# Own staging tile and semaphore for the last pair's fourth FFN operand group, with the tail steps reordered

A Trainium2 kernel in raw Bass, reviewed for correctness before it was run.

## The reference

~~~python
import numpy as np
import jax
import jax.numpy as jnp
def _softmax(x, axis=-1):
    return jax.nn.softmax(x, axis=axis)
def _gelu(x):
    return jax.nn.gelu(x, approximate=True)
def _silu(x):
    return jax.nn.silu(x)
def _sigmoid(x):
    return jax.nn.sigmoid(x)
def _layernorm(x, axis=-1, eps=1e-05):
    m = jnp.mean(x, axis=axis, keepdims=True)
    v = jnp.var(x, axis=axis, keepdims=True)
    return (x - m) / jnp.sqrt(v + eps)
def _scatter_add(tgt, idx, src, axis=0):
    return tgt.at[idx].add(src)
def _segment_sum(src, seg, n):
    return jax.ops.segment_sum(src, seg, n)
kernel_name = 'mk_flamingo_gated_d1_seqx_r2_0164e8'
def setup_inputs(seed: int=0):
    np.random.seed(seed)
    _w = jnp.asarray
    def _rec_inputs():
        import jax
        import jax.numpy as jnp
        _rk = jax.random.key(seed)
        x = -0.0003929 + 0.9999 * jax.random.normal(jax.random.fold_in(_rk, 1), (4, 2048, 512), jnp.float32)
        _lenS = 2048 - jax.random.randint(jax.random.fold_in(_rk, 7), (4,), 0, max(1, 2048 // 4) + 1, jnp.int32)
        _lenS2 = 77 - jax.random.randint(jax.random.fold_in(_rk, 8), (4,), 0, max(1, 77 // 4) + 1, jnp.int32)
        _ctx_768P = jax.random.normal(jax.random.fold_in(_rk, 11), (4, 16, 384), jnp.float32)
        _ctx_768c = jax.random.dirichlet(jax.random.fold_in(_rk, 511), 0.3 * jnp.ones((16,), jnp.float32), (4, 77))
        _ctx_768t = jnp.einsum('bsk,bkd->bsd', _ctx_768c, _ctx_768P)
        _ctx_768t = _ctx_768t * jax.lax.rsqrt(jnp.mean(jnp.square(_ctx_768t)) + 1e-12) * 0.953939
        ctx_768 = 2.09791e-05 + 1.00001 * (_ctx_768t + 0.3 * jax.random.normal(jax.random.fold_in(_rk, 611), (4, 77, 384), jnp.float32))
        _g = jax.random.normal(jax.random.fold_in(_rk, 9001), (2, 1), jnp.float32)
        _g = jnp.sign(_g) * jnp.maximum(jnp.abs(_g), 1.0) + (_g == 0) * 1.0
        g_xattn = _g[0]
        g_ffn = _g[1]
        return (x, ctx_768, g_xattn, g_ffn)
    x, ctx_768, g_xattn, g_ffn = _rec_inputs()
    def _L0_xattn_setup():
        import jax, jax.numpy as jnp
        import numpy as np
        HEADS = 16
        DIM_HEAD = 64
        SCALE = DIM_HEAD ** (-0.5)
        key = jax.random.key(seed)
        ks = jax.random.split(key, 7)
        B, SQ, SKV, QD, CD, ID = (4, 2048, 512, 512, 384, HEADS * DIM_HEAD)
        s = lambda d: 1.0 / np.sqrt(d)
        return {'x': jax.random.normal(ks[0], (B, SQ, QD), jnp.float32), 'context': jax.random.normal(ks[1], (B, SKV, CD), jnp.float32), 'Wq': jax.random.normal(ks[2], (QD, ID), jnp.float32) * s(QD), 'Wk': jax.random.normal(ks[3], (CD, ID), jnp.float32) * s(CD), 'Wv': jax.random.normal(ks[4], (CD, ID), jnp.float32) * s(CD), 'Wo': jax.random.normal(ks[5], (ID, QD), jnp.float32) * s(ID), 'bo': jnp.zeros((QD,), jnp.float32)}
    _L0_xattn_all = _L0_xattn_setup()
    _L0_xattn_in = {k: v for k, v in _L0_xattn_all.items() if k in ('Wq', 'Wk', 'Wv', 'Wo', 'bo')}
    del _L0_xattn_all
    def _L0_ffn_setup():
        import jax, jax.numpy as jnp
        import numpy as np
        NUM_OPS, B, T, D = (8, 8, 256, 512)
        key = jax.random.key(seed)
        k1, k2, k3, k4 = jax.random.split(key, 4)
        x = jax.random.normal(k1, (B, T, D), dtype=jnp.float32)
        W = jax.random.normal(k2, (NUM_OPS, D, D), dtype=jnp.float32) * 0.02
        b = jnp.zeros((NUM_OPS, D), dtype=jnp.float32)
        logits = 0.001 * jax.random.normal(k3, (NUM_OPS,), dtype=jnp.float32)
        u = jax.random.uniform(k4, (NUM_OPS,), dtype=jnp.float32, minval=1e-06, maxval=1.0 - 1e-06)
        return {'x': x, 'W': W, 'b': b, 'logits': logits, 'u': u}
    _L0_ffn_all = _L0_ffn_setup()
    _L0_ffn_in = {k: v for k, v in _L0_ffn_all.items() if k in ('W', 'b', 'logits', 'u')}
    del _L0_ffn_all
    return {'x': x, 'ctx_768': ctx_768, 'g_xattn': g_xattn, 'g_ffn': g_ffn, 'L0_xattn_Wq': _L0_xattn_in['Wq'], 'L0_xattn_Wk': _L0_xattn_in['Wk'], 'L0_xattn_Wv': _L0_xattn_in['Wv'], 'L0_xattn_Wo': _L0_xattn_in['Wo'], 'L0_xattn_bo': _L0_xattn_in['bo'], 'L0_ffn_W': _L0_ffn_in['W'], 'L0_ffn_b': _L0_ffn_in['b'], 'L0_ffn_logits': _L0_ffn_in['logits'], 'L0_ffn_u': _L0_ffn_in['u']}
def reference(x, ctx_768, g_xattn, g_ffn, L0_xattn_Wq, L0_xattn_Wk, L0_xattn_Wv, L0_xattn_Wo, L0_xattn_bo, L0_ffn_W, L0_ffn_b, L0_ffn_logits, L0_ffn_u):
    import jax
    import jax.numpy as jnp
    def _L0_xattn_ref(x, context, Wq, Wk, Wv, Wo, bo):
        import jax, jax.numpy as jnp
        import numpy as np
        HEADS = 16
        DIM_HEAD = 64
        SCALE = DIM_HEAD ** (-0.5)
        b, sq, _ = x.shape
        def split_heads(t):
            return t.reshape(b, -1, HEADS, DIM_HEAD).transpose(0, 2, 1, 3)
        q = split_heads(x @ Wq)
        k = split_heads(context @ Wk)
        v = split_heads(context @ Wv)
        sim = jnp.einsum('bhid,bhjd->bhij', q, k) * SCALE
        attn = jax.nn.softmax(sim, axis=-1)
        out = jnp.einsum('bhij,bhjd->bhid', attn, v)
        out = out.transpose(0, 2, 1, 3).reshape(b, sq, HEADS * DIM_HEAD)
        return out @ Wo + bo
    def _L0_ffn_ref(x, W, b, logits, u):
        import jax, jax.numpy as jnp
        import numpy as np
        NUM_OPS, B, T, D = (8, 8, 256, 512)
        gumbel = -jnp.log(-jnp.log(u))
        idx = jnp.argmax(jax.nn.log_softmax(logits) + gumbel)
        out = jnp.einsum('btd,de->bte', x, W[idx]) + b[idx]
        return out
    x = x + jnp.tanh(g_xattn[0]) * _L0_xattn_ref(_layernorm(x, axis=-1), ctx_768, L0_xattn_Wq, L0_xattn_Wk, L0_xattn_Wv, L0_xattn_Wo, L0_xattn_bo)
    x = x + jnp.tanh(g_ffn[0]) * _L0_ffn_ref(_layernorm(x, axis=-1), L0_ffn_W, L0_ffn_b, L0_ffn_logits, L0_ffn_u)
    return x
_drawn_inputs = setup_inputs
def setup_inputs(seed=0):
    import zlib
    import numpy as np
    out = dict(_drawn_inputs(seed))
    spreads = {'L0_xattn_bo': (0.0, 0.1), 'L0_ffn_b': (0.0, 0.1)}
    factors = {}
    for name, (base, spread) in spreads.items():
        noise = np.random.default_rng([zlib.crc32(name.encode()), seed]).standard_normal(out[name].shape)
        drawn = base * np.exp(spread * noise) if base else spread * noise
        out[name] = jnp.asarray(drawn.astype(out[name].dtype))
    for name, factor in factors.items():
        out[name] = (out[name] * factor).astype(out[name].dtype)
    return out
~~~

## The kernel before

This version passed the check below.

Parts that the change does not touch are left out, as marked.

~~~python
from contextlib import ExitStack
import concourse.bass as bass
from concourse import mybir
ALU = mybir.AluOpType
ACT = mybir.ActivationFunctionType
AX = mybir.AxisListType
F32 = mybir.dt.float32
F16 = mybir.dt.float16
U32 = mybir.dt.uint32
P = 128
HEADS = 16
DH = 64
EPS = 1e-5
FOLD_BITS = 7
XN_BITS = 8
PROB_BITS = 14
WF_BITS = 12
FLOOR = 1e-15
def flamingo_layer(nc, x, ctx_in, g_xattn, g_ffn, wq, wk, wv, wo, bo, ffn_w, ffn_b, logits, u, out):
    B, SQ, D = x.shape
    _, J, CD = ctx_in.shape
    ID = HEADS * DH
    HJ = HEADS * J
    NOPS = ffn_w.shape[0]
    KT = D // P
    CT = CD // P
    HP = ID // P
    BJ = B * J
    NQ = SQ // P
    NC = -(-HJ // P)
    PW = 2 * J
    CORE = DH
    REST = J - CORE
    MAIN = HEADS * CORE // P
    BODY = (NC - 1) * P
    TAIL = HJ - BODY
    TH = TAIL // 2
    LOW = NC * P
    KEYS = 2 * NC * P
    SIDE = 4 * P
    FOURS = HP // 2
    assert BODY == (MAIN + 1) * P and TAIL % 2 == 0 and TAIL + TH <= P
    HB = 512 // J
    BANKS = [(h, min(h + HB, HEADS)) for h in range(0, HEADS, HB)]
    NT = B * NQ
    RING = 2 * B
    FIRST = 6
    LOOPS = (NT - 2 - FIRST) // RING
    HD = D // 2
    PAIRS = NT // 2 - 1
    PRODUCTS = 7
    assert B == 4 and D == 512 and len(BANKS) == 3 and (NT - 2 - FIRST) % RING == 0
    with ExitStack() as stack:
        def sb(name, shape, dt=F32):
            return stack.enter_context(nc.sbuf_tensor(name, shape, dt))
        def sem(name):
            return stack.enter_context(nc.semaphore(name))
        class Carve:
            def __init__(self, base):
                self.base, self.at = base, 0
            def take(self, words):
                self.at += words
                return self.base[:, self.at - words:self.at]
        A_WORDS = B * HJ
# ... lines 65 to 80 left out
        MAIN_WORDS = B * 2 * MAIN * D // 2
# ... lines 82 to 102 left out
        pT = c.take(KEYS // 2).bitcast(F16).rearrange("p (c n) -> p c n", n=P)
        wf_split = c.take(PRODUCTS * D).bitcast(F16).rearrange("p (m s k n) -> p m s k n", m=PRODUCTS, s=2, k=2)
        x2T_at = c.at
        x2T = c.take(PRODUCTS * HD).bitcast(F16)
        x2s = c.take(D).bitcast(F16)
        room_a = c.take(D)
        room_c = c.take(HD)
        bias = c.take(D)
        assert c.at == 16592
        ident = bias[:, 0:P]
        xT_second = xr[:, RING - 1, :].bitcast(F16).rearrange("p (s k n) -> p s k n", s=2, k=KT)
        pT_last = fold_area[:, 0:KEYS // 2].bitcast(F16).rearrange("p (c n) -> p c n", n=P)
        c = Carve(fold_area)
        c.at = A_WORDS
        lone_stage = [c.take(D).bitcast(F16).rearrange("p (s n) -> p s n", s=2) for _ in range(2)]
        lone_turned = [c.take(D).bitcast(F16).rearrange("p (s j k n) -> p s j k n", s=2, j=2, k=2) for _ in range(2)]
        corner_raw = c.take(D).rearrange("p (k n) -> p k n", k=2)
        corner_split = c.take(D).bitcast(F16).rearrange("p (s k n) -> p s k n", s=2, k=2)
        wf_raw = at(x2T_at, KT * D).rearrange("p (k n) -> p k n", k=KT)
        wf_quarter = [[wf_raw[:, 2 * r:2 * r + 2, n * HD:(n + 1) * HD] for n in range(2)] for r in range(2)]
        wf_sum = [room.rearrange("p (k n) -> p k n", k=2) for room in (xr[:, RING - 2, :], xr[:, RING - 1, :], room_b)]
        c = Carve(work)
        c.at = folds
        kT = c.take(HP * BJ).rearrange("p (h n) -> p h n", h=HP)
        wqT = c.take(HP * D).rearrange("p (h n) -> p h n", h=HP)
        k_stage = [c.take(2 * BJ).rearrange("p (e n) -> p e n", e=2),
                   at(D + HP * BJ, 2 * BJ).rearrange("p (e n) -> p e n", e=2)]
        assert c.at <= x2T_at and D + HP * BJ + 2 * BJ <= RING * D
        free = x2T_at + KT * D
        v_stage = [at(start, 2 * D).rearrange("p (e n) -> p e n", e=2) for start in (x2T_at, free)]
        side_stage = [at(start, B * HEADS * REST).rearrange("p (b n) -> p b n", b=B) for start in (x2T_at + 2 * D, free)]
# ... lines 134 to 139 left out
        VV, WO, KK, WQ, WF = range(5)
        FROM = [0, 6, 11, 16, 19]
        PARTS = [5, 4, 4, 2, 1]
# ... lines 143 to 157 left out
        banks = stack.enter_context(nc.psum_tensor("banks", [P, 8, 512], F32))
        S_BANKS = 4
# ... lines 160 to 192 left out
            sem("x_stats"), sem("x_var"), sem("ve1_ready"), sem("x_rstd"), sem("xn_ready"))
        x_hi, x_lo, xT_turned = sem("x_hi"), sem("x_lo"), sem("xT_turned")
        s_done, mx_ready, nmx_ready, exp_done = sem("s_done"), sem("mx_ready"), sem("nmx_ready"), sem("exp_done")
        rsum_ready, p_ready, p_hi, p_lo, pT_turned, pad_zeroed = (
            sem("rsum_ready"), sem("p_ready"), sem("p_hi"), sem("p_lo"), sem("pT_turned"), sem("pad_zeroed"))
        p_tail, pT_parts = sem("p_tail"), [sem(f"pT_part{i}") for i in range(3)]
        o_done, x2_ready, x2_stats, x2_var, ve2_ready, x2_rstd, x2n_ready, x2b_ready = (
            sem("o_done"), sem("x2_ready"), sem("x2_stats"), sem("x2_var"), sem("ve2_ready"), sem("x2_rstd"), sem("x2n_ready"), sem("x2b_ready"))
        x2_summed, x2_hi, x2_lo, x2T_turned = sem("x2_summed"), sem("x2_hi"), sem("x2_lo"), sem("x2T_turned")
        f_done, f_added, out_ready = sem("f_done"), sem("f_added"), sem("out_ready")
        x2_lone_hi, x2_lone_lo, f_lone = sem("x2_lone_hi"), sem("x2_lone_lo"), sem("f_lone")
        x2T_high, x2T_low = ([sem(f"{w}{n}") for n in range(2)] for w in ("x2T_high", "x2T_low"))
        corner_loaded, corner_hi, corner_lo = sem("corner_loaded"), sem("corner_hi"), sem("corner_lo")
        block = stack.enter_context(nc.Block())
        def tile(o, m, lag):
            return o + (m + lag) // RING, (m + lag) % RING
        def valid(o):
            return not isinstance(o, int) or 0 <= o < NT // RING
        def nth(o, m, per=1):
            return o * (RING * per) + m * per
        def nth_pair(o, m, per=1):
            return o * (RING // 2 * per) + m // 2 * per
        def number(o, m):
            return o * RING + m if isinstance(o, int) else None
        def is_tile(o, m, *n):
            return number(o, m) in n
        def positive(o, m, back):
            return not isinstance(o, int) or o * RING + m - back >= 0
        def paired(o, m):
            return not isinstance(o, int) or 0 <= o * RING + m < 2 * PAIRS
        def rows_of(o, m):
            return m % B, bass.ds((o * 2 + m // B) * P, P)
        GROUPS = 4
        def group_place(g):
            start = 2 * g * 2 * HD
            count = 1 if g == 3 else 2
            return x2T[:, start:start + count * 2 * HD].rearrange("p (s j k n) -> p s j k n", s=2, j=count, k=2)
        def group_stage(g):
            return x2s[:, 0:2 * (HD if g == 3 else D)].rearrange("p (s n) -> p s n", s=2)
        def operand(i):
            g, j = ((0, 0), (0, 1), (2, 0), (1, 0), (3, 0), (1, 1), (2, 1))[i]
            return group_place(g)[:, :, j]
        def lone_bank(n, half):
            return banks[:, 2 * (n - 2 * PAIRS) + half, 0:HD]
        AS_LOADED, AS_SUMMED = (0, 1, 6), (4, 3, 2, 5)
        def xn_place(o, m):
            return room_b if is_tile(o, m, 0, 1) else xn_late
        def xT_place(o, m):
            return xT_second if is_tile(o, m, 1) else xT
        PIECES = [(0, 2), (2, 3)]
        EARLY = BANKS[1][1] * CORE // P
# ... lines 244 to 260 left out
        UNITS = KT * HP
        VALUES = B * FOURS
        ROUND = [0, 4, 6, 2]
        STAGED_VALUES = [3, 6, 9, 12, 14]
        STAGED_KEYS = [3, 7, 11, 15, 19, 23, 25]
        V_PIECES = [(0, 2), (2, 4), (4, 8)]
        V_GROUPS = [(0, 2), (2, 4), (4, 6), (6, 7), (7, 8)]
        PROJECT, REMAINDER, VALUE, SPREAD, TURN, KEY, PASS = range(7)
        VISITS = [(PROJECT, 0), (PROJECT, 1), (PROJECT, 2), (REMAINDER, 0), (VALUE, 0), (PROJECT, 3), (REMAINDER, 1), (VALUE, 1),
# ... lines 270 to 284 left out
        LAST_FOLDED = (1, 2, 3, 0)
# ... lines 286 to 299 left out
        def pair_banks(first):
            return banks[:, first:first + 2, 0:BJ].rearrange("p e (b j) -> p e b j", b=B)
        def pair_of_stage(stage):
            return stage.rearrange("p e (b j) -> p e b j", b=B)
        def pair_of_heads(k, s, h):
# ... lines 305 to 316 left out
        def by_rest(ap):
            return ap.rearrange("p (h n) -> p h n", n=REST)
        def low(lo, value, scale, hi):
            return nc.vector.scalar_tensor_tensor(out=lo, in0=value, scalar=scale, in1=hi, op0=ALU.mult, op1=ALU.subtract)
        @block.sync
        def _(sp):
# ... lines 323 to 325 left out
            sp.dma_start(pick[0:1, 8:8 + NOPS], u.rearrange("(a n) -> a n", a=1)).then_inc(small_loaded, 16)
            sp.dma_start(room_b, bo.rearrange("(a n) -> a n", a=1).to_broadcast([P, D])).then_inc(bo_loaded, 16)
            for n in range(4):
                rows = slice(n * HP // 4, (n + 1) * HP // 4)
# ... lines 330 to 343 left out
            def turn_x(o1, m1):
                due(x_lo, nth(o1, m1) + 1)
                if positive(o1, m1, 1) and not is_tile(o1, m1, 1):
                    due(s_done, nth(o1, m1, len(BANKS)))
                sp.dma_start_transpose(xT_place(o1, m1).rearrange("p s k n -> p (s k) n"),
                                       xs.rearrange("p s n -> p (s n)")).then_inc(xT_turned, 16)
            def load_x(ol, ml):
                if positive(ol, ml, RING):
                    sp.wait_ge(out_stored[ml], nth(ol, 0, 16) // RING if isinstance(ol, int) else ol * 16)
                if is_tile(ol, ml, RING - 1):
                    sp.wait_ge(xT_turned, 32)
                batch, rows = rows_of(ol, ml)
                sp.dma_start(xr[:, ml, :], x[batch, rows, :]).then_inc(x_loaded[ml], 16)
            def turn_group(g):
                sp.dma_start_transpose(group_place(g).rearrange("p s j k n -> p (s j k) n"),
                                       group_stage(g).rearrange("p s n -> p (s n)")).then_inc(x2T_turned, 16)
            sp.wait_ge(pads_set, 1)
            for t in range(KT):
                sp.wait_ge(side_lo, 4 * (t + 1))
                sp.dma_start_transpose(vw_side[:, t].rearrange("p b c n -> p (b c) n"),
                                       sides[:, t].rearrange("p b n -> p (b n)")).then_inc(side_turned, 16)
            sp.wait_ge(bo_ready, 3)
            sp.wait_ge(side_turned, 16 * KT)
            for b in range(B):
                for s in range(2):
                    sp.dma_start(vw_side[TAIL + TH:TAIL + TH + 1, :, b, 2 * s + 1, :],
                                 bo_split[0:1, s, :].rearrange("p (t n) -> p t n", t=KT)).then_inc(bo_set, 16)
            sp.wait_ge(v_folded, 4 * VALUES)
# ... lines 372 to 379 left out
            def step(o, m):
                o1, m1 = tile(o, m, 1)
                if m % 2 == 0:
# ... lines 383 to 386 left out
                    if valid(pair[0]) and paired(*pair):
                        due(x2_lo, nth_pair(*pair, GROUPS) + 3)
                        if positive(*pair, 2):
                            due(f_done, nth_pair(*pair, PRODUCTS))
                        turn_group(2)
                    for lag in (2, 3):
                        ol, ml = tile(o, m, lag)
                        if valid(ol):
                            load_x(ol, ml)
                    if valid(o1) and not is_tile(o, m, 0):
                        turn_x(o1, m1)
                    if is_tile(o, m, NT):
                        turn_lone(NT - 2)
                    if valid(pair[0]) and paired(*pair):
                        due(x2_lo, nth_pair(*pair, GROUPS) + 4)
                        turn_group(3)
                else:
                    pair = tile(o, m, -3)
                    if valid(pair[0]) and paired(*pair):
                        due(x2_lo, nth_pair(*pair, GROUPS) + 1)
                        if positive(*pair, 2):
                            due(f_done, nth_pair(*pair, PRODUCTS) - PRODUCTS + 2)
                        turn_group(0)
                    if valid(o1):
                        turn_x(o1, m1)
                    if valid(pair[0]) and paired(*pair):
                        due(x2_lo, nth_pair(*pair, GROUPS) + 2)
                        if positive(*pair, 2):
                            due(f_done, nth_pair(*pair, PRODUCTS) - PRODUCTS + 6)
                        turn_group(1)
                if is_tile(o, m, NT - 1):
                    sp.wait_ge(s_done, len(BANKS) * NT)
                    sp.dma_start(corner_raw, ffn_w[bass.ds(op, 1), 0:HD, HD:D].rearrange("o (k p) n -> p (o k) n", p=P)).then_inc(corner_loaded, 16)
                if valid(o):
                    turned = probs_place(o, m)
# ... lines 422 to 446 left out
            def store_pair(o, m):
                sp.wait_ge(f_added, nth_pair(o, m, PRODUCTS) + PRODUCTS)
                for half in range(2):
                    batch, rows = rows_of(o, m + half)
                    sp.dma_start(out[batch, rows, :], xr[:, m + half, :]).then_inc(out_stored[m + half], 16)
            def turn_lone(n):
                place, stage = lone_turned[n - 2 * PAIRS], lone_stage[n - 2 * PAIRS]
                due(x2_lone_hi, n - 2 * PAIRS + 1)
                sp.dma_start_transpose(place[:, 0].rearrange("p j k n -> p (j k) n"), stage[:, 0, :]).then_inc(x2T_high[n - 2 * PAIRS], 16)
                due(x2_lone_lo, n - 2 * PAIRS + 1)
                sp.dma_start_transpose(place[:, 1].rearrange("p j k n -> p (j k) n"), stage[:, 1, :]).then_inc(x2T_low[n - 2 * PAIRS], 16)
            def store_lone(n):
                o, m = tile(0, 0, n)
# ... lines 460 to 472 left out
        def _(pool):
# ... lines 474 to 493 left out
            def side_split(t):
                value, side = side_stage[t % 2], sides[:, t]
                pool.wait_ge(side_staged, 2 * (t + 1))
                nc.gpsimd.tensor_copy(side[:, :, 0:P + TAIL], value).then_inc(side_hi, 1)
                pool.wait_ge(side_hi, t + 1)
                nc.gpsimd.tensor_tensor(side[:, :, 2 * P:3 * P], value[:, :, 0:P], side[:, :, 0:P], ALU.subtract).then_inc(side_lo, 1)
                for n, at in enumerate((P + TAIL, 3 * P + TAIL)):
                    half = slice(P + n * TH, P + (n + 1) * TH)
                    nc.gpsimd.tensor_tensor(side[:, :, at:at + TH], value[:, :, half], side[:, :, half], ALU.subtract).then_inc(side_lo, 1)
                nc.gpsimd.tensor_copy(side[:, :, 3 * P:3 * P + TAIL], side[:, :, P:P + TAIL]).then_inc(side_lo, 1)
            def value_split(n):
                m = staged_before(n)
                value = v_stage[m % 2]
                pool.wait_ge(v_staged, m + 1)
                nc.gpsimd.tensor_copy(value_chunks(n, 0), value).then_inc(v_stage_hi, 1)
                pool.wait_ge(v_stage_hi, m + 1)
                nc.gpsimd.tensor_tensor(value_chunks(n, 1), value, value_chunks(n, 0), ALU.subtract).then_inc(v_stage_lo, 1)
            def key_split(v):
                k, h = key_unit(v)
                n = key_staged_before(v)
                value = pair_of_stage(k_stage[n % 2])
                pool.wait_ge(k_staged, n + 1)
                nc.gpsimd.tensor_copy(pair_of_heads(k, 0, h), value).then_inc(k_stage_hi, 1)
                pool.wait_ge(k_stage_hi, n + 1)
                nc.gpsimd.tensor_tensor(pair_of_heads(k, 1, h), value, pair_of_heads(k, 0, h), ALU.subtract).then_inc(k_stage_lo, 1)
            for kind, n in VISITS:
                if kind == REMAINDER:
# ... lines 521 to 547 left out
            def step(o, m):
# ... lines 549 to 557 left out
                if valid(o2) and m % 2 == 1 and paired(o2, m2):
                    pair = nth_pair(o2, m2, GROUPS)
                    left, right = slice(0, HD), slice(HD, D)
                    if positive(o2, m2, 2):
                        pool.wait_ge(x2_lo, pair)
                    nc.gpsimd.tensor_tensor(room_c, room_b[:, left], room_b[:, right], ALU.add).then_inc(x2_summed, 1)
                    pool.wait_ge(x2_summed, pair + 1)
                    nc.gpsimd.tensor_tensor(room_b[:, left], room_a[:, left], room_b[:, left], ALU.subtract).then_inc(x2_summed, 1)
                    pool.wait_ge(x2_summed, pair + 2)
                    pool.wait_ge(x2_lo, pair + 1)
                    nc.gpsimd.tensor_tensor(room_a[:, left], room_c, room_a[:, left], ALU.subtract).then_inc(x2_summed, 1)
                    pool.wait_ge(x2_summed, pair + 3)
                    nc.gpsimd.tensor_tensor(room_a[:, right], room_a[:, right], room_a[:, left], ALU.subtract).then_inc(x2_summed, 1)
                if valid(o2):
                    if is_tile(o2, m2, 0):
# ... lines 573 to 582 left out
        def _(act):
# ... lines 584 to 596 left out
            act.wait_ge(pick_step, 5)
            nc.scalar.activation(pick[0:1, 48:56], pick[0:1, 40:48], ACT.Ln, scale=-1.0).then_inc(pick_step, 1)
            act.wait_ge(gates_loaded, 32)
            nc.scalar.activation(gates, gate_in, ACT.Tanh).then_inc(gate_ready, 1)
            def x_normalized(o1, m1):
                act.wait_ge(x_rstd, nth(o1, m1, 2) + 2)
                if not is_tile(o1, m1, 0, 1):
                    act.wait_ge(xT_turned, nth(o1, m1, 16))
                    act.wait_ge(p_lo, nth(o1, m1, 4) - 4)
                nc.scalar.activation(xn_place(o1, m1), xr[:, m1, :], ACT.Identity, bias=nm1, scale=rstd1).then_inc(xn_ready, 1)
            def x_high(o1, m1):
                act.wait_ge(xn_ready, nth(o1, m1) + 1)
                if positive(o1, m1, 1):
                    act.wait_ge(xT_turned, nth(o1, m1, 16))
                nc.scalar.activation(xs[:, 0, :], xn_place(o1, m1), ACT.Copy, scale=2.0 ** XN_BITS).then_inc(x_hi, 1)
            for h0, h1 in V_GROUPS:
                act.wait_ge(v_done, h1)
# ... lines 614 to 620 left out
            act.wait_ge(v_copied, len(V_GROUPS))
            nc.scalar.activation(vT[:, 5:HP, :], vT[:, 5:HP, :], ACT.Copy, scale=scale_v).then_inc(v_scaled_end, 1)
            def side_copied(t):
                act.wait_ge(side_done, 2 * (t + 1))
# ... lines 625 to 628 left out
                for e in range(2):
                    place = side_stage[t % 2].rearrange("p b (i e m) -> p b i e m", i=FOURS, e=2)[:, :, :, e, :]
                    value = banks[:, pair_of(REMAINDER, t) + e, 0:B * HP * REST].rearrange("p (b i m) -> p b i m", b=B, i=FOURS)
                    nc.scalar.copy(place, value).then_inc(side_staged, 1)
            def value_high(n):
                first = pair_of(VALUE, n)
# ... lines 635 to 657 left out
            def copy_q(n):
                first = pair_of(TURN, n)
                act.wait_ge(wqT_done, 2 * n + 2)
                act.wait_ge(scale_q_ready, 1)
                nc.scalar.activation(wqT[:, 2 * n:2 * n + 2, :], banks[:, first:first + 2, :], ACT.Copy, scale=scale_q).then_inc(wqT_copied[n % 2], 1)
            for kind, n in VISITS:
                if kind == PROJECT and n > 0:
# ... lines 665 to 678 left out
            def exponentials(o, m, k):
# ... lines 680 to 684 left out
                for h in range(h0, h1):
                    nc.scalar.activation(probs_of(h, h + 1), s_bank(m, k)[:, (h - h0) * J:(h - h0 + 1) * J], ACT.Exp,
                                         bias=nmx[:, h:h + 1], scale=exp_scale, accum_out=sums[:, h:h + 1]).then_inc(exp_done, 1)
            def probs_high(o, m, n):
                h0, h1 = heads_of(PIECES[n])
                act.wait_ge(p_ready, nth(o, m, 2) + n + 1)
                if not positive(o, m, 1):
                    act.wait_ge(pad_zeroed, 2)
                elif n == 0:
                    act.wait_ge(pT_turned, nth(o, m, 16))
                    if is_tile(o, m, 1):
                        for part_turned in pT_parts:
                            act.wait_ge(part_turned, 16)
                values = by_head(probs_of(h0, h1))
                nc.scalar.activation(by_core(ps[:, h0 * CORE:h1 * CORE]), values[:, :, 0:CORE], ACT.Copy,
                                     scale=2.0 ** PROB_BITS).then_inc(p_hi, 1)
                nc.scalar.activation(by_rest(ps[:, MAIN * P + h0 * REST:MAIN * P + h1 * REST]), values[:, :, CORE:J], ACT.Copy,
                                     scale=2.0 ** PROB_BITS).then_inc(p_hi, 1)
            def group_high(g, value):
                nc.scalar.activation(group_stage(g)[:, 0, :], value, ACT.Copy, scale=2.0 ** XN_BITS).then_inc(x2_hi, 1)
            def group_high_of(o, m, g):
                if positive(o, m, 2) or g > 0:
                    act.wait_ge(x2T_turned, nth_pair(o, m, 16 * GROUPS) + 16 * g)
                if g == 0:
                    act.wait_ge(x2n_ready, nth(o, m) + 1)
                    if is_tile(o, m, 0):
                        act.wait_ge(wf_lo, PRODUCTS)
                    group_high(0, room_a)
                elif g == 1:
                    act.wait_ge(x2n_ready, nth(o, m) + 2)
                    act.wait_ge(x2_summed, nth_pair(o, m, GROUPS) + 2)
                    group_high(1, room_b)
                elif g == 2:
                    act.wait_ge(x2_summed, nth_pair(o, m, GROUPS) + 4)
                    group_high(2, room_a)
                else:
                    group_high(3, room_c)
            def lone_high(n):
                act.wait_ge(x2n_ready, n + 1)
                nc.scalar.activation(lone_stage[n - 2 * PAIRS][:, 0, :], room_b if n % 2 else room_a, ACT.Copy,
                                     scale=2.0 ** XN_BITS).then_inc(x2_lone_hi, 1)
            def corner_high():
                act.wait_ge(corner_loaded, 16)
                nc.scalar.activation(corner_split[:, 0], corner_raw, ACT.Copy, scale=scale_f).then_inc(corner_hi, 1)
            def weights_high(places):
                (b11, b12), (b21, b22) = wf_quarter
                t1, t2, t4 = wf_sum
                act.wait_ge(scale_f_ready, 1)
                act.wait_ge(wf_again, 16)
                for i in places:
                    if i == 4:
                        act.wait_ge(wf_summed, 4)
                    part = (b11, b21, t2, b12, t1, t4, b22)[i]
                    nc.scalar.activation(wf_split[:, i, 0], part, ACT.Copy, scale=scale_f).then_inc(wf_hi, 1)
            def step(o, m):
                o1, m1 = tile(o, m, 1)
# ... lines 741 to 747 left out
                if grouped:
                    group_high_of(*pair, 2 if m % 2 == 0 else 0)
                if valid(o):
                    exponentials(o, m, 0)
                    exponentials(o, m, 1)
                if is_tile(o, m, 2):
                    act.wait_ge(bias_loaded, 16)
                    act.wait_ge(gate_ready, 1)
                    nc.scalar.activation(bias, bias, ACT.Copy, scale=gates[:, 1:2]).then_inc(bias_ready, 1)
                if grouped:
                    if is_tile(o, m, NT):
                        corner_high()
                        lone_high(NT - 2)
                    group_high_of(*pair, 3 if m % 2 == 0 else 1)
                if valid(o):
                    exponentials(o, m, 2)
                    probs_high(o, m, 0)
                    probs_high(o, m, 1)
                    act.wait_ge(p_hi, nth(o, m, 4) + 4)
                    nc.scalar.copy(ps.rearrange("p (s n) -> p s n", s=2)[:, :, HJ:HJ + TH],
                                   ps[:, BODY:HJ].rearrange("p (s n) -> p s n", s=2)).then_inc(p_tail, 1)
                if is_tile(o, m, 0):
                    weights_high(AS_LOADED)
                if is_tile(o, m, 1):
                    weights_high(AS_SUMMED)
            steps(act, step)
        @block.vector
        def _(dve):
# ... lines 776 to 806 left out
            def x_low(o1, m1):
                dve.wait_ge(x_hi, nth(o1, m1) + 1)
                low(xs[:, 1, :], xn_place(o1, m1), 2.0 ** XN_BITS, xs[:, 0, :]).then_inc(x_lo, 1)
            def value_part(n):
                dve.wait_ge(v_copied, n + 1)
# ... lines 812 to 820 left out
            dve.wait_ge(bo_loaded, 16)
            nc.vector.tensor_reduce(bo_scale, room_b, AX.X, ALU.max, apply_absolute_value=True).then_inc(bo_parts, 1)
            dve.wait_ge(bo_parts, 1)
            nc.vector.tensor_scalar(bo_scale, bo_scale, FLOOR, None, ALU.max).then_inc(bo_parts, 1)
# ... lines 825 to 883 left out
            key_part(1)
            nc.vector.tensor_scalar(room_b, room_b, scale_v, None, ALU.mult).then_inc(bo_ready, 1)
            dve.wait_ge(bo_ready, 1)
            nc.vector.tensor_copy(bo_split[0:1, 0, :], room_b[0:1, :]).then_inc(bo_ready, 1)
            dve.wait_ge(bo_ready, 2)
            nc.vector.tensor_tensor(bo_split[0:1, 1, :], room_b[0:1, :], bo_split[0:1, 0, :], ALU.subtract).then_inc(bo_ready, 1)
            for kind, n in VISITS:
                if kind == VALUE:
# ... lines 892 to 927 left out
            NB = len(BANKS)
# ... lines 929 to 941 left out
            def probs_low(o, m, n):
# ... lines 943 to 946 left out
                cols = slice(h0 * CORE, h1 * CORE)
                low(by_core(lo[:, cols]), values[:, :, 0:CORE], 2.0 ** PROB_BITS, by_core(hi[:, cols])).then_inc(p_lo, 1)
                cols = slice(MAIN * P + h0 * REST, MAIN * P + h1 * REST)
                low(by_rest(lo[:, cols]), values[:, :, CORE:J], 2.0 ** PROB_BITS, by_rest(hi[:, cols])).then_inc(p_lo, 1)
            def attention_sum(o, m):
                dve.wait_ge(o_done, nth(o, m) + 1)
                if not positive(o, m, 1):
                    dve.wait_ge(o_scale_ready, 2)
                nc.vector.scalar_tensor_tensor(out=xr[:, m, :], in0=o_ps, scalar=o_scale, in1=xr[:, m, :],
                                               op0=ALU.mult, op1=ALU.add).then_inc(x2_ready, 1)
                dve.wait_ge(x2_ready, nth(o, m) + 1)
                nc.vector.bn_stats(bn2, xr[:, m, :]).then_inc(x2_stats, 1)
            def x2_variance(o, m):
                nc.vector.bn_aggr(mv2, bn2).then_inc(x2_var, 1)
            def x2_normalized(o, m):
                dve.wait_ge(x2_rstd, nth(o, m) + 1)
                if m % 2 == 1 and not positive(o, m, 2):
                    dve.wait_ge(wf_lo, PRODUCTS)
                elif positive(o, m, 2):
                    dve.wait_ge(x2_lo, nth_pair(o, m, GROUPS) - (1 if m % 2 == 0 else 2))
                nc.vector.tensor_scalar(room_b if m % 2 else room_a, xr[:, m, :], mv2[:, 0:1], rstd2, ALU.subtract, ALU.mult).then_inc(x2n_ready, 1)
            def group_low(g, value):
                low(group_stage(g)[:, 1, :], value, 2.0 ** XN_BITS, group_stage(g)[:, 0, :]).then_inc(x2_lo, 1)
            def group_low_of(o, m, g):
                dve.wait_ge(x2_hi, nth_pair(o, m, GROUPS) + g + 1)
                group_low(g, (room_a, room_b, room_a, room_c)[g])
            def lone_low(n):
                dve.wait_ge(x2_lone_hi, n - 2 * PAIRS + 1)
                low(lone_stage[n - 2 * PAIRS][:, 1, :], room_b if n % 2 else room_a, 2.0 ** XN_BITS,
                    lone_stage[n - 2 * PAIRS][:, 0, :]).then_inc(x2_lone_lo, 1)
            def corner_low():
                dve.wait_ge(corner_hi, 1)
                nc.vector.scalar_tensor_tensor(out=corner_split[:, 1], in0=corner_raw, scalar=scale_f, in1=corner_split[:, 0],
                                               op0=ALU.mult, op1=ALU.subtract).then_inc(corner_lo, 1)
            def added(o, m, i):
                part = (chain, side_sum, chain, cross, chain, cross, chain)[i]
                ends = is_tile(o, m, NT - 4)
                done = ((3, 1, 4, 2, 5, 6, 7) if ends else (1, 2, 3, 4, 5, 6, 7))[i]
                tile_half = (0, 0, 1, 1, 1, 1, 0)[i]
                cols = (slice(0, HD), slice(0, HD), slice(0, HD), slice(HD, D), slice(HD, D), slice(0, HD), slice(HD, D))[i]
                half = xr[:, m + tile_half, cols]
                dve.wait_ge(f_done, nth_pair(o, m, PRODUCTS) + done)
                if i == 0:
                    dve.wait_ge(x2b_ready, nth(o, m) + 2)
                    if not positive(o, m, 2):
                        dve.wait_ge(f_scale_ready, 1)
                if i in (1, 5):
                    dve.wait_ge(f_added, nth_pair(o, m, PRODUCTS) + i + (0 if i == 1 else -1 if ends else -2))
                if i == 4:
                    dve.wait_ge(f_added, nth_pair(o, m, PRODUCTS) + i)
                nc.vector.scalar_tensor_tensor(out=half, in0=part, scalar=f_scale, in1=half, op0=ALU.mult, op1=ALU.add).then_inc(f_added, 1)
            def lone_output(n, half):
# ... lines 999 to 1009 left out
                    dve.wait_ge(wf_hi, highs + n + 1)
                    nc.vector.scalar_tensor_tensor(out=wf_split[:, i, 1], in0=part, scalar=scale_f, in1=wf_split[:, i, 0],
                                                   op0=ALU.mult, op1=ALU.subtract).then_inc(wf_lo, 1)
            def last_steps():
                pair, left, last = tile(0, 0, NT - 4), tile(0, 0, NT - 2), tile(0, 0, NT - 1)
                added(*tile(0, 0, NT - 6), 6)
                dve.wait_ge(x2_stats, NT - 1)
                x2_variance(*left)
                group_low_of(*pair, 2)
                x2_normalized(*left)
                corner_low()
                lone_low(NT - 2)
                for i in (0, 1, 3):
                    added(*pair, i)
                group_low_of(*pair, 3)
                attention_sum(*last)
                dve.wait_ge(x2_stats, NT)
                x2_variance(*last)
                added(*pair, 2)
                x2_normalized(*last)
                lone_low(NT - 1)
                added(*pair, 4)
                lone_output(NT - 2, 0)
                lone_output(NT - 2, 1)
                added(*pair, 5)
                added(*pair, 6)
                lone_output(NT - 1, 0)
# ... lines 1037 to 1101 left out
        def _(pe):
            def split_products(ps, lhs, rhs, first, last, onto=False):
                for n, (l, r) in enumerate(((0, 0), (0, 1), (1, 0))):
                    mm = nc.tensor.matmul(ps, lhs(l), rhs(r), start=first and n == 0, stop=last and n == 2, skip_group_check=onto)
# ... lines 1106 to 1294 left out
            def product(o, m, i):
                pair = nth_pair(o, m, PRODUCTS)
                place = (chain, side_sum, chain, cross, chain, cross, chain)[i]
                start = i in (0, 1, 3)
                ends = is_tile(o, m, NT - 4)
                if ends and i in (1, 3):
                    pe.wait_ge(f_added, pair - PRODUCTS + 6)
                    pe.wait_ge(x2T_turned, nth_pair(o, m, 16 * GROUPS) + (16 if i == 1 else 32))
                if i == 0:
                    if not positive(o, m, 2):
                        pe.wait_ge(wf_lo, PRODUCTS)
                    else:
                        pe.wait_ge(f_added, pair)
                    pe.wait_ge(x2T_turned, nth_pair(o, m, 16 * GROUPS) + 16)
                if i == 2:
                    pe.wait_ge(x2T_turned, nth_pair(o, m, 16 * GROUPS) + 48)
                if i == 4:
                    pe.wait_ge(x2T_turned, nth_pair(o, m, 16 * GROUPS) + 64)
                if i in (2, 4, 5, 6):
                    pe.wait_ge(f_added, pair + {2: 1, 4: 4 if ends else 3, 5: 4, 6: 5}[i])
                x2 = operand(i)
                for k in range(2):
                    mm = split_products(place, lambda s: x2[:, s, k, :], lambda s: wf_split[:, i, s, k, :], start and k == 0, k == 1, i in (2, 4, 5, 6))
                mm.then_inc(f_done, 1)
            def lone(n):
                turned = lone_turned[n - 2 * PAIRS]
                if n == NT - 2:
                    pe.wait_ge(exp_done, HEADS * NT)
                    pe.wait_ge(corner_lo, 1)
                for s in range(2):
# ... lines 1325 to 1367 left out
_INS = ["x", "ctx_768", "g_xattn", "g_ffn", "L0_xattn_Wq", "L0_xattn_Wk", "L0_xattn_Wv", "L0_xattn_Wo", "L0_xattn_bo",
        "L0_ffn_W", "L0_ffn_b", "L0_ffn_logits", "L0_ffn_u"]
def kernel(**inputs):
# ... lines 1371 to 1376 left out
    for name in _INS:
        a = np.ascontiguousarray(inputs[name])
        arrays[f"in_{name}"] = a
        args.append(nc.dram_tensor(f"in_{name}", a.shape, mb.dt.from_np(a.dtype), kind="ExternalInput").ap())
    shape = inputs["x"].shape
    args.append(nc.dram_tensor("out_0", shape, mb.dt.float32, kind="ExternalOutput").ap())
# ... lines 1383 to 1386 left out
~~~

## The change

The FFN on each pair of row tiles feeds its seven products from four operand groups. All four share the fp16 staging tile `x2s`, so each group must wait until the previous transpose has read it. For the last pair, the fourth group gets its own staging space in the retired part of `fold_area` and its own completion semaphore. It can then be split and queued without waiting for the third group's transpose. ScalarE and VectorE also produce this group earlier in the tail, so the last products can start sooner.

~~~diff
--- before.py
+++ after.py
@@ -117,8 +117,9 @@
         lone_stage = [c.take(D).bitcast(F16).rearrange("p (s n) -> p s n", s=2) for _ in range(2)]
         lone_turned = [c.take(D).bitcast(F16).rearrange("p (s j k n) -> p s j k n", s=2, j=2, k=2) for _ in range(2)]
         corner_raw = c.take(D).rearrange("p (k n) -> p k n", k=2)
         corner_split = c.take(D).bitcast(F16).rearrange("p (s k n) -> p s k n", s=2, k=2)
+        last_group = c.take(HD).bitcast(F16).rearrange("p (s n) -> p s n", s=2)
         wf_raw = at(x2T_at, KT * D).rearrange("p (k n) -> p k n", k=KT)
         wf_quarter = [[wf_raw[:, 2 * r:2 * r + 2, n * HD:(n + 1) * HD] for n in range(2)] for r in range(2)]
         wf_sum = [room.rearrange("p (k n) -> p k n", k=2) for room in (xr[:, RING - 2, :], xr[:, RING - 1, :], room_b)]
         c = Carve(work)
@@ -201,8 +202,9 @@
         x2_summed, x2_hi, x2_lo, x2T_turned = sem("x2_summed"), sem("x2_hi"), sem("x2_lo"), sem("x2T_turned")
         f_done, f_added, out_ready = sem("f_done"), sem("f_added"), sem("out_ready")
         x2_lone_hi, x2_lone_lo, f_lone = sem("x2_lone_hi"), sem("x2_lone_lo"), sem("f_lone")
         x2T_high, x2T_low = ([sem(f"{w}{n}") for n in range(2)] for w in ("x2T_high", "x2T_low"))
+        last_turned = sem("last_turned")
         corner_loaded, corner_hi, corner_lo = sem("corner_loaded"), sem("corner_hi"), sem("corner_lo")
         block = stack.enter_context(nc.Block())
         def tile(o, m, lag):
             return o + (m + lag) // RING, (m + lag) % RING
@@ -226,9 +228,11 @@
         def group_place(g):
             start = 2 * g * 2 * HD
             count = 1 if g == 3 else 2
             return x2T[:, start:start + count * 2 * HD].rearrange("p (s j k n) -> p s j k n", s=2, j=count, k=2)
-        def group_stage(g):
+        def group_stage(g, last=False):
+            if last:
+                return last_group
             return x2s[:, 0:2 * (HD if g == 3 else D)].rearrange("p (s n) -> p s n", s=2)
         def operand(i):
             g, j = ((0, 0), (0, 1), (2, 0), (1, 0), (3, 0), (1, 1), (2, 1))[i]
             return group_place(g)[:, :, j]
@@ -353,11 +357,11 @@
                 if is_tile(ol, ml, RING - 1):
                     sp.wait_ge(xT_turned, 32)
                 batch, rows = rows_of(ol, ml)
                 sp.dma_start(xr[:, ml, :], x[batch, rows, :]).then_inc(x_loaded[ml], 16)
-            def turn_group(g):
+            def turn_group(g, last=False):
                 sp.dma_start_transpose(group_place(g).rearrange("p s j k n -> p (s j k) n"),
-                                       group_stage(g).rearrange("p s n -> p (s n)")).then_inc(x2T_turned, 16)
+                                       group_stage(g, last).rearrange("p s n -> p (s n)")).then_inc(last_turned if last else x2T_turned, 16)
             sp.wait_ge(pads_set, 1)
             for t in range(KT):
                 sp.wait_ge(side_lo, 4 * (t + 1))
                 sp.dma_start_transpose(vw_side[:, t].rearrange("p b c n -> p (b c) n"),
@@ -398,9 +402,9 @@
                     if is_tile(o, m, NT):
                         turn_lone(NT - 2)
                     if valid(pair[0]) and paired(*pair):
                         due(x2_lo, nth_pair(*pair, GROUPS) + 4)
-                        turn_group(3)
+                        turn_group(3, is_tile(o, m, NT))
                 else:
                     pair = tile(o, m, -3)
                     if valid(pair[0]) and paired(*pair):
                         due(x2_lo, nth_pair(*pair, GROUPS) + 1)
@@ -699,12 +703,13 @@
                 nc.scalar.activation(by_core(ps[:, h0 * CORE:h1 * CORE]), values[:, :, 0:CORE], ACT.Copy,
                                      scale=2.0 ** PROB_BITS).then_inc(p_hi, 1)
                 nc.scalar.activation(by_rest(ps[:, MAIN * P + h0 * REST:MAIN * P + h1 * REST]), values[:, :, CORE:J], ACT.Copy,
                                      scale=2.0 ** PROB_BITS).then_inc(p_hi, 1)
-            def group_high(g, value):
-                nc.scalar.activation(group_stage(g)[:, 0, :], value, ACT.Copy, scale=2.0 ** XN_BITS).then_inc(x2_hi, 1)
+            def group_high(g, value, last=False):
+                nc.scalar.activation(group_stage(g, last)[:, 0, :], value, ACT.Copy, scale=2.0 ** XN_BITS).then_inc(x2_hi, 1)
             def group_high_of(o, m, g):
-                if positive(o, m, 2) or g > 0:
+                last = g == 3 and is_tile(o, m, NT - 4)
+                if (positive(o, m, 2) or g > 0) and not last:
                     act.wait_ge(x2T_turned, nth_pair(o, m, 16 * GROUPS) + 16 * g)
                 if g == 0:
                     act.wait_ge(x2n_ready, nth(o, m) + 1)
                     if is_tile(o, m, 0):
@@ -717,9 +722,9 @@
                 elif g == 2:
                     act.wait_ge(x2_summed, nth_pair(o, m, GROUPS) + 4)
                     group_high(2, room_a)
                 else:
-                    group_high(3, room_c)
+                    group_high(3, room_c, last)
             def lone_high(n):
                 act.wait_ge(x2n_ready, n + 1)
                 nc.scalar.activation(lone_stage[n - 2 * PAIRS][:, 0, :], room_b if n % 2 else room_a, ACT.Copy,
                                      scale=2.0 ** XN_BITS).then_inc(x2_lone_hi, 1)
@@ -756,10 +761,11 @@
                     nc.scalar.activation(bias, bias, ACT.Copy, scale=gates[:, 1:2]).then_inc(bias_ready, 1)
                 if grouped:
                     if is_tile(o, m, NT):
                         corner_high()
+                    group_high_of(*pair, 3 if m % 2 == 0 else 1)
+                    if is_tile(o, m, NT):
                         lone_high(NT - 2)
-                    group_high_of(*pair, 3 if m % 2 == 0 else 1)
                 if valid(o):
                     exponentials(o, m, 2)
                     probs_high(o, m, 0)
                     probs_high(o, m, 1)
@@ -964,13 +970,14 @@
                     dve.wait_ge(wf_lo, PRODUCTS)
                 elif positive(o, m, 2):
                     dve.wait_ge(x2_lo, nth_pair(o, m, GROUPS) - (1 if m % 2 == 0 else 2))
                 nc.vector.tensor_scalar(room_b if m % 2 else room_a, xr[:, m, :], mv2[:, 0:1], rstd2, ALU.subtract, ALU.mult).then_inc(x2n_ready, 1)
-            def group_low(g, value):
-                low(group_stage(g)[:, 1, :], value, 2.0 ** XN_BITS, group_stage(g)[:, 0, :]).then_inc(x2_lo, 1)
+            def group_low(g, value, last=False):
+                stage = group_stage(g, last)
+                low(stage[:, 1, :], value, 2.0 ** XN_BITS, stage[:, 0, :]).then_inc(x2_lo, 1)
             def group_low_of(o, m, g):
                 dve.wait_ge(x2_hi, nth_pair(o, m, GROUPS) + g + 1)
-                group_low(g, (room_a, room_b, room_a, room_c)[g])
+                group_low(g, (room_a, room_b, room_a, room_c)[g], g == 3 and is_tile(o, m, NT - 4))
             def lone_low(n):
                 dve.wait_ge(x2_lone_hi, n - 2 * PAIRS + 1)
                 low(lone_stage[n - 2 * PAIRS][:, 1, :], room_b if n % 2 else room_a, 2.0 ** XN_BITS,
                     lone_stage[n - 2 * PAIRS][:, 0, :]).then_inc(x2_lone_lo, 1)
@@ -1018,11 +1025,11 @@
                 group_low_of(*pair, 2)
                 x2_normalized(*left)
                 corner_low()
                 lone_low(NT - 2)
+                group_low_of(*pair, 3)
                 for i in (0, 1, 3):
                     added(*pair, i)
-                group_low_of(*pair, 3)
                 attention_sum(*last)
                 dve.wait_ge(x2_stats, NT)
                 x2_variance(*last)
                 added(*pair, 2)
@@ -1308,9 +1315,12 @@
                     pe.wait_ge(x2T_turned, nth_pair(o, m, 16 * GROUPS) + 16)
                 if i == 2:
                     pe.wait_ge(x2T_turned, nth_pair(o, m, 16 * GROUPS) + 48)
                 if i == 4:
-                    pe.wait_ge(x2T_turned, nth_pair(o, m, 16 * GROUPS) + 64)
+                    if ends:
+                        pe.wait_ge(last_turned, 16)
+                    else:
+                        pe.wait_ge(x2T_turned, nth_pair(o, m, 16 * GROUPS) + 64)
                 if i in (2, 4, 5, 6):
                     pe.wait_ge(f_added, pair + {2: 1, 4: 4 if ends else 3, 5: 4, 6: 5}[i])
                 x2 = operand(i)
                 for k in range(2):
~~~

## The check

The check is the build for the chip, then a run in the instruction-level simulator with its race detector on. The run must end, and the outputs must be finite and agree with the reference within bounds. The ways it can end:

A. it passes
B. a data race: two accesses to the same memory (SBUF, PSUM or DRAM) that nothing orders, a PSUM bank conflict among them
C. a semaphore race: a wait that different increments can meet, or an increment or clear that is not ordered with a wait and can change what the wait sees
D. deadlock or hang: instructions wait on each other for ever, whether the build finds the cycle, the simulator stops, or the run times out
E. NaN or inf turns up in an output or on the way
F. wrong values: finite, but they differ from the reference by more than the check allows
G. a read of memory that was never written or still holds another tile's data, or an access out of bounds
H. the build refuses the kernel: no space, an operand or instruction that the hardware rules do not allow, or a check of the builder such as low-precision accumulation
I. the chip stops the program with an error

## The review, before the run

Numbers used: NT = 64, RING = 8, PAIRS = 31, GROUPS = 4, HD = 256, A_WORDS = 4928. The last pair is tiles 60 and 61, pair index 30. Its groups 2 and 3 are handled in step 64.

**Space and bounds of `last_group`.** The carve starts at 4928. The lone tiles take 2048 words and the corner 1024, so `last_group` covers words 8000–8256 of `fold_area`. `pT_last` ends at 1280. The size of `fold_area` is not shown. A split-fp16 score operand needs 4 × 4928 words, and even its second 4928-word chunk ends at 9856. The view is 512 fp16 as `s=2, n=256`, the same shape as `group_stage(3)`. Its offset of 32000 bytes is a multiple of 32.

**Old contents of that space.** The score matmuls read it. SP waits `s_done, len(BANKS) * NT` before loading `corner_raw`. ACT waits `corner_loaded` in `corner_high()`, which still precedes `group_high_of(*pair, 3 ...)`. VectorE writes its half only after `x2_hi`. Both writes are therefore ordered after the last read.

**Writers and reader of `last_group`.**
- ACT's group 3 write raises `x2_hi` to 124.
- `group_low_of` waits for 4·30+3+1 = 124, writes the low half and raises `x2_lo` to 124.
- SP's `due(x2_lo, ... + 4)` waits for 124 before `turn_group(3, is_tile(o, m, NT))`.
- Nothing writes the tile again.

**Agreement of the selectors.** SP tests step 64. ACT, VectorE and PE test tile 60. `tile(8, 0, -4)` is (7, 4), which is number 60. Inside the register loops `number` returns None, so the old path stays.

**The dropped wait.** ACT no longer waits `x2T_turned` ≥ 1968 before group 3. That wait protected `x2s`, which this group no longer touches. `room_c` is ready because group 2 already waited `x2_summed` +4 on the same engine. No later pair rewrites `room_c`.

**Semaphore counts.** `x2T_turned` now ends at 1920+48 = 1968. Product 2 needs exactly 1968. Products 1, 3 and 0 need 1936, 1952 and 1936. The only visible wait for 1984 was product 4, which now takes `last_turned` ≥ 16 from its single DMA. The separate semaphore matters because groups 2 and 3 may now be in flight together, and a shared count could be met by a mixture of their increments.

**Products 5 and 6.** They add no transpose wait. In the ending order 1, 3, 0, 2, 4, 5, 6, product 2 has already waited for groups 0 to 2, so operands (1,1) and (2,1) are present.

**Destination reuse.** `group_place(3)` was last read by product 4 of the previous pair. SP waits `f_done` ≥ 210 before `turn_group(2)`, and group 3 follows in SP's order.

**Order and deadlock.**
- ACT runs group 2, corner, group 3, then lone 62.
- VectorE runs low 2, normalise 62, corner low, lone low 62, low 3, then the additions.
- SP turns group 2, lone 62, then group 3.
- `lone_low` waits for `lone_high`, which now sits behind group 3 high. That needs only `x2_summed` and the corner, both independent of later VectorE work.
- Group 3 low needs no product, so moving it ahead of additions 0, 1 and 3 adds no cycle.
- `x2_normalized(62)` needs `x2_lo` ≥ 123, and tile 63 needs 122. Neither depends on group 3's new place.

**Transposes and numerics.** All transposes stay on SP's queue, so they form one stream. The DMA chapter of the Trainium skill forbids concurrent transposes on different streams. Scales, splits and product order are unchanged.

**Least trusted place.** The unseen size of `fold_area` comes first, followed by a possible unseen wait for the old 1984 total on `x2T_turned`. The layout argument and the visible tail make both unlikely.

Chances: A 0.89, B 0.04, C 0.01, D 0.03, E 0.003, F 0.01, G 0.007, H 0.01, I 0.00.

Forecast: A.

## The result

The version passed the check. It also gave the right result on a Trainium2 chip.

## An earlier try

An earlier version of this change failed with a semaphore race:

~~~text
SemaphoreRace: SP (I-697) increments semaphore 240:x2T_turned from 1968 to 1984 and is not ordered after PE (I-5650)'s wait for it >= 1968, which can be met by SP (I-688) (incremented it to 1968) and also by this update: on hardware the wait may pass after either.
~~~

From that version to this one:

~~~diff
--- before.py
+++ after.py
@@ -197,18 +197,19 @@
         rsum_ready, p_ready, p_hi, p_lo, pT_turned, pad_zeroed = (
             sem("rsum_ready"), sem("p_ready"), sem("p_hi"), sem("p_lo"), sem("pT_turned"), sem("pad_zeroed"))
         p_tail, pT_parts = sem("p_tail"), [sem(f"pT_part{i}") for i in range(3)]
         o_done, x2_ready, x2_stats, x2_var, ve2_ready, x2_rstd, x2n_ready, x2b_ready = (
             sem("o_done"), sem("x2_ready"), sem("x2_stats"), sem("x2_var"), sem("ve2_ready"), sem("x2_rstd"), sem("x2n_ready"), sem("x2b_ready"))
         x2_summed, x2_hi, x2_lo, x2T_turned = sem("x2_summed"), sem("x2_hi"), sem("x2_lo"), sem("x2T_turned")
         f_done, f_added, out_ready = sem("f_done"), sem("f_added"), sem("out_ready")
         x2_lone_hi, x2_lone_lo, f_lone = sem("x2_lone_hi"), sem("x2_lone_lo"), sem("f_lone")
         x2T_high, x2T_low = ([sem(f"{w}{n}") for n in range(2)] for w in ("x2T_high", "x2T_low"))
+        last_turned = sem("last_turned")
         corner_loaded, corner_hi, corner_lo = sem("corner_loaded"), sem("corner_hi"), sem("corner_lo")
         block = stack.enter_context(nc.Block())
         def tile(o, m, lag):
             return o + (m + lag) // RING, (m + lag) % RING
         def valid(o):
             return not isinstance(o, int) or 0 <= o < NT // RING
         def nth(o, m, per=1):
             return o * (RING * per) + m * per
         def nth_pair(o, m, per=1):
@@ -353,19 +354,19 @@
             def load_x(ol, ml):
                 if positive(ol, ml, RING):
                     sp.wait_ge(out_stored[ml], nth(ol, 0, 16) // RING if isinstance(ol, int) else ol * 16)
                 if is_tile(ol, ml, RING - 1):
                     sp.wait_ge(xT_turned, 32)
                 batch, rows = rows_of(ol, ml)
                 sp.dma_start(xr[:, ml, :], x[batch, rows, :]).then_inc(x_loaded[ml], 16)
             def turn_group(g, last=False):
                 sp.dma_start_transpose(group_place(g).rearrange("p s j k n -> p (s j k) n"),
-                                       group_stage(g, last).rearrange("p s n -> p (s n)")).then_inc(x2T_turned, 16)
+                                       group_stage(g, last).rearrange("p s n -> p (s n)")).then_inc(last_turned if last else x2T_turned, 16)
             sp.wait_ge(pads_set, 1)
             for t in range(KT):
                 sp.wait_ge(side_lo, 4 * (t + 1))
                 sp.dma_start_transpose(vw_side[:, t].rearrange("p b c n -> p (b c) n"),
                                        sides[:, t].rearrange("p b n -> p (b n)")).then_inc(side_turned, 16)
             sp.wait_ge(bo_ready, 3)
             sp.wait_ge(side_turned, 16 * KT)
             for b in range(B):
                 for s in range(2):
@@ -1309,19 +1310,22 @@
                 if i == 0:
                     if not positive(o, m, 2):
                         pe.wait_ge(wf_lo, PRODUCTS)
                     else:
                         pe.wait_ge(f_added, pair)
                     pe.wait_ge(x2T_turned, nth_pair(o, m, 16 * GROUPS) + 16)
                 if i == 2:
                     pe.wait_ge(x2T_turned, nth_pair(o, m, 16 * GROUPS) + 48)
                 if i == 4:
-                    pe.wait_ge(x2T_turned, nth_pair(o, m, 16 * GROUPS) + 64)
+                    if ends:
+                        pe.wait_ge(last_turned, 16)
+                    else:
+                        pe.wait_ge(x2T_turned, nth_pair(o, m, 16 * GROUPS) + 64)
                 if i in (2, 4, 5, 6):
                     pe.wait_ge(f_added, pair + {2: 1, 4: 4 if ends else 3, 5: 4, 6: 5}[i])
                 x2 = operand(i)
                 for k in range(2):
                     mm = split_products(place, lambda s: x2[:, s, k, :], lambda s: wf_split[:, i, s, k, :], start and k == 0, k == 1, i in (2, 4, 5, 6))
                 mm.then_inc(f_done, 1)
             def lone(n):
                 turned = lone_turned[n - 2 * PAIRS]
                 if n == NT - 2:
~~~

## Which parts matter

Each of these was run through the same check:

- the change without its part at lines 357 to 402 (from `def turn_group(g):`) of the kernel before: failed with a semaphore race ("SemaphoreRace: SP (I-697) increments semaphore 240:x2T_turned from 1968 to 1984 and is not ordered after PE (I-5650)'s wait for it >= 1968, which can be met by SP (I-688) (incremented it to 1968) and also by this update: on hardware the wait may pass after either.")
- the change without its part at lines 703 to 721 (from `def group_high(g, value):`) of the kernel before: passed the check
- the change without its part at lines 1022 to 1312 (from `for i in (0, 1, 3):`) of the kernel before: deadlocked ("DeadlockException: Deadlock detected! / simulate(): machine quiescent with 5 timeline(s) still parked — deadlock: /   core 0 I-3585: parked on SemWait { wait: SyncWait { sync_type: semaphore, id: 241, ant_name: Some("f_done"), wait_mode: sem_ge_imm, wait_value: Some(215), wait_reg: None }, receive_overhead_ns: 11 }")

## Why

The change drops one wait, and the separate tile and semaphore go with that. In the kernel before, ScalarE waited `act.wait_ge(x2T_turned, nth_pair(o, m, 16 * GROUPS) + 16 * g)` before writing group 3. For the last pair (tiles 60 and 61, pair 30) that is 30·64 + 48 = 1968. It kept `x2s` from being overwritten while group 2 was being transposed. It also meant that the transpose of group 3 started only after all increments of group 2's had arrived.

**The semaphore.** Without that wait, the transposes of groups 2 and 3 can be in flight together. The earlier try still let both increment `x2T_turned`, and it failed: the step from 1968 to 1984 was not ordered after PE's wait for 1968. That number is product 2's wait, 1920 + 48. The printed difference to this version is only the semaphore, so this comparison settles its need. The Trainium skill's page "DMA: Bandwidth & Descriptors" gives the mechanism: a DMA's engines finish independently, so early increments of a later transfer can fill an earlier one's count.

Now `turn_group(3, is_tile(o, m, NT))` increments `last_turned`, and product 4 waits `pe.wait_ge(last_turned, 16)`. One transfer increments it, so 16 has one meaning. `x2T_turned` stops at 1968. Its remaining transposes still go one at a time, because groups 0, 1 and 2 keep their ScalarE waits.

**Both ends must change.** Without the SP part, the same race was reported. That variant would also have read `x2s` instead of `last_group` and never incremented `last_turned`; the race was reported first.

Without the part at lines 1022 to 1312, the run deadlocked.
- In code order, PE's product 4 first waits for `x2T_turned`, here 1984 again, and only then reaches `mm.then_inc(f_done, 1)`.
- VectorE's `added(*pair, 4)` comes after additions 0, 1, 3 and 2 and waits for `f_done` at 210 + 5 = 215, the number in the message.
- SP's group 3 transpose raises `last_turned`, so nothing takes `x2T_turned` past 1968. VectorE waits for PE, and PE waits for an increment that no code makes.

That run also restored the old VectorE order. The old order alone was not run; the shown code gives it no cycle.

**The staging tile.** `last_group` lies at words 8000 to 8256 of `fold_area`, after the corner tiles. SP waits `sp.wait_ge(s_done, len(BANKS) * NT)` before the corner load. `corner_high()` waits for that load and precedes group 3 on ScalarE. VectorE follows through `x2_hi` 124 and SP through `x2_lo` 124.

**The destination.** `group_place(3)` was last read by pair 29. SP's `due(f_done, nth_pair(*pair, PRODUCTS))`, 210 here, comes before `turn_group(2)` and so before group 3 in SP's order.

**A pass that says little.** Without the ScalarE part at lines 703 to 721 the check passed, although ScalarE then wrote the high half into `x2s` and SP still transposed `last_group`. A likely reason is in `low`: VectorE computes the scaled value minus `stage[:, 0, :]`, whatever that holds, so the two halves still sum to about the value if the leftover is finite and of moderate size. Precision should fall, since a larger low half is rounded more coarsely to fp16 and `split_products` omits low times low. That variant also kept the old ScalarE wait for 1968, so dropping the wait is not needed for passing; and the bounds did not catch this mismatch.

**Not settled.** The size and earlier contents of `fold_area`, the body of `due` and several tail lines are not shown. Neither the staging tile alone nor the reordering alone was run. No timings are shown, so any gain is unknown.

## On a chip

This version also gave the right result on a Trainium2 chip, as reported. One good run there does not rule out a mixed semaphore count in the earlier try, which was not run on a chip as far as shown; the Trainium skill's page "DMA: Bandwidth & Descriptors" says the engines of one transfer finish independently, so such an error depends on timing.

## The review in hindsight

The forecast was right. The deciding step was "The separate semaphore matters because groups 2 and 3 may now be in flight together, and a shared count could be met by a mixture of their increments." That is the race the earlier try hit. The count "`x2T_turned` now ends at 1920+48 = 1968" also predicts the deadlock of the run that kept the old PE wait.

One statement was too narrow. Of the dropped wait the review says "That wait protected `x2s`, which this group no longer touches." The wait also kept the increments of two transposes on one semaphore apart. The review reached this from the other side under the counts, so the conclusion stands.

The size argument for `fold_area` rested on what a "split-fp16 score operand needs", although the allocation is not shown. The review named this as its least trusted place, and the pass closes it only as far as a run can.

## What to carry to other kernels

When a wait is removed because a buffer got its own copy, ask what else the wait ordered; it may have kept two DMAs on one semaphore from being in flight together. Give a transfer that may now overlap an earlier one, and whose early increments can fill a wait for the earlier one's count, its own semaphore, then recount the old semaphore's final total and move every wait for a value it no longer reaches. A pass does not show that writer and reader of a high and low split use the same tile: here a variant whose high half went to another tile still passed.
